# A change to a kernel

A Trainium2 kernel in raw Bass. Each change is traced through the code before it is run; then its result is given, and at the end why.

## The inputs

From the reference program:

~~~python
kernel_name = 'mk_decoder_preln_d1_seqx_r4_f136d1'
~~~

The reference program's inputs, by name, type and shape:

~~~text
x: float32 [4, 512, 256]
ctx_1024: float32 [4, 512, 256]
L0_attn_W_in: float32 [768, 256]
L0_attn_conv_w: float32 [384, 1, 4]
L0_attn_conv_b: float32 [384]
L0_attn_W_g: float32 [768, 384]
L0_attn_b_g: float32 [768]
L0_attn_forget_base: float32 [384]
L0_attn_W_out: float32 [256, 384]
L0_xattn_wq: float32 [256, 256]
L0_xattn_bq: float32 [256]
L0_xattn_wk: float32 [256, 256]
L0_xattn_bk: float32 [256]
L0_xattn_wv: float32 [256, 256]
L0_xattn_bv: float32 [256]
L0_xattn_wo: float32 [256, 256]
L0_xattn_bo: float32 [256]
L0_xattn_pos_bias: float32 [512, 512]
L0_xattn_gamma: float32 [256]
L0_xattn_beta: float32 [256]
L0_xattn_w1: float32 [256, 1024]
L0_xattn_b1: float32 [1024]
L0_xattn_w2: float32 [1024, 256]
L0_xattn_b2: float32 [256]
L0_ffn_wqkv: float32 [2, 256, 1536]
L0_ffn_q_scale: float32 [2, 64]
L0_ffn_k_scale: float32 [2, 64]
L0_ffn_wo: float32 [2, 512, 256]
L0_ffn_ln_g: float32 [2, 256]
L0_ffn_ln_b: float32 [2, 256]
L0_ffn_w1: float32 [2, 256, 1364]
L0_ffn_b1: float32 [2, 1364]
L0_ffn_w2: float32 [2, 682, 256]
L0_ffn_b2: float32 [2, 256]
~~~

## The kernel

This version passes the check below. Parts that the changes do not touch are left out, as marked.

~~~python
from contextlib import ExitStack
import concourse.bass as bass
from concourse import mybir
F32 = mybir.dt.float32
F32R = mybir.dt.float32r
ALU = mybir.AluOpType
ACT = mybir.ActivationFunctionType
AX_X = mybir.AxisListType.X
P = 128
NB, T, D = 4, 512, 256
TT = T // P
NT = NB * TT
KD = D // P
# ... lines 14 to 18 left out
LAYERS, HEADS, DH = 2, 8, 64
INNER = HEADS * DH
KI = INNER // P
# ... lines 22 to 25 left out
WM_PIECE = 356
WM_QUARTER = WM_PIECES * WM_PIECE
WIN_COLS, WG_COLS = KD * 2 * RH, KR * 2 * RH
W1_COLS, W2_COLS = KD * 2 * HID, KH * D
WM_COLS = NB * WM_QUARTER
HFULL = (KH - 1) * P
G_LAST = 64
L_LAST = 64
# ... lines 34 to 39 stand in the diff
BETA_EPS = 1e-6
FAR = 1e30
C_CONVW, C_CONVB, C_BG, C_FB = 0, 12, 15, 21
C_BQ, C_BK, C_BV, C_B1 = 24, 26, 28, 30
NCOL = 38
# ... lines 45 to 48 left out
def build(nc, x, ctx_in, cols_in, rows_in, w_in, w_gate, w_out, wq, wk, wv, wo_x, pos_bias,
          w1_x, w2_x, lcols_in, qk_scale, rope, wqkv, wo_l, wm_l, out):
    with ExitStack() as ctx:
        def sb(name, shape, dt=F32, stack=ctx):
            return stack.enter_context(nc.sbuf_tensor(name, shape, dt))
        def signals(names):
            return [ctx.enter_context(nc.semaphore(n)) for n in names.split()]
        bank = [ctx.enter_context(nc.psum_tensor(f"bank{i}", [P, 512], F32)) for i in range(8)]
        stream = sb("stream", [P, NT, D])
        cols = sb("cols", [P, NCOL])
        ident = sb("ident", [P, P])
        minus_half = sb("minus_half", [P, 2 * HEADS])
        mask = sb("mask", [P, 2 * P])
# ... lines 62 to 69 left out
        inner = sb("inner", [P, NT, D])
        w_stage = sb("w_stage", [P, KD * 3 * INNER])
# ... lines 72 to 74 left out
        wo_sb = sb("wo_sb", [P, KI, D])
# ... lines 76 to 87 left out
        emb = sb("emb", [P, NT, D], stack=st12)
# ... lines 89 to 135 left out
        wqkv_hi = sb("wqkv_hi", [P, KD, 3 * INNER], F32R)
        wqkv_lo = sb("wqkv_lo", [P, KD, 3 * INNER], F32R)
# ... lines 138 to 141 left out
        q_t = sb("q_t", [P, KI, P])
        squares = sb("squares", [P, 2, INNER])
        rot = sb("rot", [P, 4, INNER])
        wm_hi = sb("wm_hi", [P, WM_COLS], F32R)
        wm_lo = sb("wm_lo", [P, WM_COLS], F32R)
        q_tok = sb("q_tok", [P, 2, INNER])
        k_tok = sb("k_tok", [P, 2, INNER])
# ... lines 149 to 152 left out
        v_tok = sb("v_tok", [P, TT, INNER])
# ... lines 154 to 157 left out
        shifted = sb("shifted", [P, TT, P])
        h_t = sb("h_t", [P, KD, T])
        shifts = (shifted, squares[:, 0, :].rearrange("p (t c) -> p t c", c=P))
        st_att = ExitStack()
        rsum_heads = sb("rsum_heads", [P, HEADS, DH], stack=st_att)
# ... lines 163 to 171 stand in the diff
        hidden_lo = sb("hidden_lo", [P, KH - 1, T], F32R)
        (x0_in, xr_in, col_in, w1s_in, wg_in, aft_in, ctx_sem, pos_in, mlp_in) = signals(
            "x0_in xr_in col_in w1s_in wg_in aft_in ctx_sem pos_in mlp_in")
        (pool_ready, fb_step, fb_vec, ready_consts) = signals("pool_ready fb_step fb_vec ready_consts")
# ... lines 176 to 187 left out
        (c_zero, c_tab, c_xs, c_xt, c_xt_out, c_p, c_sq, c_v, c_ss, c_clip, c_rn, c_rq, c_rope, c_add,
         c_kn, c_t, c_kt, c_qt, c_qk, c_tt, c_ex, c_pt, c_pt_out, c_pv, c_ri, c_rb, c_rt, c_rt_out, c_ot_out,
         c_wo, c_res) = signals(
            "c_zero c_tab c_xs c_xt c_xt_out c_p c_sq c_v c_ss c_clip c_rn c_rq c_rope c_add c_kn c_t "
            "c_kt c_qt c_qk c_tt c_ex c_pt c_pt_out c_pv c_ri c_rb c_rt c_rt_out c_ot_out c_wo c_res")
# ... lines 193 to 207 left out
        tiles = lambda b: bass.ts(b, TT) if not isinstance(b, int) else slice(b * TT, (b + 1) * TT)
# ... lines 209 to 212 left out
        def wait_alone(engine, sem, value):
            engine.wait_ge(sem, value)
            if not isinstance(value, int):
                engine.nop(nofuse=True)
        @block.sync
        def _(sp):
# ... lines 219 to 224 left out
            sp.dma_start(stream[:, 2 * TT:NT, :], xv[:, 2 * TT:NT, :]).then_inc(xr_in, 16)
# ... lines 226 to 232 left out
            for i, src in enumerate((wq, wk, wv)):
                sp.dma_start(w_raw[:, i * KD * D:(i + 1) * KD * D], src.rearrange("p k n -> p (k n)"))\
# ... lines 235 to 237 left out
            sp.wait_ge(a_in, 6 * NB)
            sp.dma_start(emb[:, 0:NT - TT, :], cv[:, 0:NT - TT, :]).then_inc(ctx_sem, 16)
            sp.wait_ge(a_full, 6 * NB)
            sp.dma_start(emb[:, NT - TT:NT, :], cv[:, NT - TT:NT, :]).then_inc(ctx_last, 16)
# ... lines 242 to 247 stand in the diff
                sp.dma_start(wo_sb[:, :, :], wo_l[l]).then_inc(wo_in, 16)
            def load_mlp(l, b):
                sp.dma_start(w_stage[:, 0:WM_QUARTER], wm_l[l, :, b * WM_QUARTER:(b + 1) * WM_QUARTER])\
                    .then_inc(wm_in, 16)
            def stack_weights(l):
# ... lines 253 to 255 left out
                for row, src in ((0, hi[0:HLAST + 1, :]), (HLAST + 1, lo[0:FIT, :]), (L_LAST, hi[0:HLAST, :]),
                                 (L_LAST + HLAST, lo[FIT:HLAST, :]), (P - 1, lo[HLAST:HLAST + 1, :])):
                    sp.dma_start(dst[row:row + src.shape[0], :], src).then_inc(w2_stacked, 16)
            def stack_last(m):
                src = last_in[:, :].bitcast(F32)
                sp.wait_ge(d_hi, KH * m + 1)
                sp.dma_start(src[HLAST + 1:L_LAST, :], src[0:FIT, :]).then_inc(d_stacked, 16)
                sp.dma_start(src[L_LAST + HLAST:P - 1, :], src[FIT:HLAST, :]).then_inc(d_stacked, 16)
            def shift(l, b):
                m = l * NB + b
                dst = shifts[b % 2]
                sp.wait_ge(c_res, l * NT + b * TT + TT)
                if b == 1:
                    sp.wait_ge(c_ss, NT * (l + 1))
# ... lines 270 to 298 left out
        def _(pool):
            pool.memset(ident[:, :], 0.0).then_inc(pool_ready, 1)
            pool.memset(minus_half[:, :], -0.5).then_inc(pool_ready, 1)
            pool.memset(raw[:, :, 0:TAPS - 1], 0.0).then_inc(pool_ready, 1)
            pool.memset(mask[:, :], 0.0).then_inc(pool_ready, 1)
            pool.memset(quarter[:, :], 0.25 * (1.0 + BETA_EPS)).then_inc(pool_ready, 1)
            pool.wait_ge(pool_ready, 5)
            pool.affine_select(out=ident[:, :], in_=ident[:, :], compare_op=ALU.not_equal, fill=1.0, base=0,
                               pattern=[[-1, P]], channel_multiplier=1).then_inc(ready_consts, 1)
            pool.affine_select(out=mask[:, :], in_=mask[:, :], compare_op=ALU.is_ge, fill=FAR, base=P,
                               pattern=[[-1, 2 * P]], channel_multiplier=1).then_inc(pool_ready, 1)
            pool.wait_ge(pool_ready, 6)
            pool.affine_select(out=mask[:, :], in_=mask[:, :], compare_op=ALU.is_ge, fill=FAR, base=0,
                               pattern=[[1, 2 * P]], channel_multiplier=-1).then_inc(ready_consts, 1)
            def rstd_of(n):
                wait_alone(pool, n_aggr, 4 * n + 4)
                pool.tensor_scalar(var_eps[:, :], mean_var[:, :, 1], 1.0, LN_EPS, ALU.mult, ALU.add)\
# ... lines 316 to 318 left out
            def round_conv(b):
                for j in range(KR):
# ... lines 321 to 323 left out
                    pool.tensor_scalar(conv_hi[:, j, :], convs[b % 2][:, j, :], 1.0, 0.0, ALU.mult, ALU.add)\
# ... lines 325 to 334 left out
            for k in range(KR):
                raw_k = w_raw[:, WIN_COLS + k * 2 * RH:WIN_COLS + (k + 1) * 2 * RH]
                pool.tensor_scalar(w_gate_hi[:, k, :], raw_k, 1.0, 0.0, ALU.mult, ALU.add).then_inc(wg_hi, 1)
# ... lines 338 to 363 left out
            def add_b2(b):
# ... lines 365 to 367 left out
                pool.tensor_tensor(a_b2[:, :, :], a_tok[:, :, :],
                                   rows[:, R_B2:R_B2 + 1, :].to_broadcast([P, TT, D]), ALU.add).then_inc(b_ab2, 1)
# ... lines 370 to 379 left out
            for i, (hi, lo) in enumerate(pieces):
                pool.tensor_scalar(hi, raw_piece(i, hi), 1.0, 0.0, ALU.mult, ALU.add).then_inc(wx_hi, 1)
# ... lines 382 to 409 left out
            def copy_tile(n, tile, par, batch_done):
                pool.wait_ge(b_res, batch_done)
                if not (isinstance(n, int) and n < 2):
                    wait_alone(pool, c_xt, n - 1)
                pool.tensor_copy(x_tile[:, par, :], inner[:, tile, :]).then_inc(c_xs, 1)
            def rotate(n, par):
                for i, dst in enumerate((q_tok, k_tok)):
                    pool.wait_ge(c_rope, 6 * n + 3 * i + 3)
                    if not (isinstance(n, int) and n < 2):
                        pool.wait_ge(c_t, 2 * n - 2)
                    pool.tensor_tensor(dst[:, par, :], rot[:, 2 * i, :], rot[:, 2 * i + 1, :], ALU.add)\
                        .then_inc(c_add, 1)
            def spread_sums(n):
                pool.wait_ge(c_rt, n)
                wait_alone(pool, c_ri, n + 1)
                pool.tensor_copy(rsum_heads[:, :, :], row_rsum[:, :].unsqueeze(2).to_broadcast([P, HEADS, DH]))\
                    .then_inc(c_rb, 1)
            def rnorm(n, par):
                pool.wait_ge(c_ss, n + 1)
                if not (isinstance(n, int) and n == 0):
# ... lines 430 to 439 left out
            def split_mlp_weights(l, b, piece):
                m = l * NB + b
                src = w_stage[:, piece * WM_PIECE:(piece + 1) * WM_PIECE]
                dst = bass.ds(b * WM_QUARTER + piece * WM_PIECE, WM_PIECE)
                wait_alone(pool, wm_in, 16 * m + 16)
                pool.tensor_copy(wm_hi[:, dst], src).then_inc(wm_copied, 1)
                pool.wait_ge(wm_copied, WM_PIECES * m + piece + 1)
                pool.tensor_tensor(wm_lo[:, dst], src, wm_hi[:, dst].bitcast(F32), ALU.subtract)\
                    .then_inc(wm_split, 1)
            def zero_first(l):
                pool.wait_ge(c_ss, NT * (l + 1))
                pool.memset(shifts[1][0:1, 0, :], 0.0).then_inc(d_zero, 1)
            def last_columns(l):
                pool.wait_ge(wm_split, WM_PIECES * NB * (l + 1))
                for dst, src in ((w1_last_hi, wm_hi), (w1_last_lo, wm_lo)):
                    cols_of = src[:, 0:W1_COLS].bitcast(F32).rearrange("p (k n) -> p k n", k=KD)
                    pool.tensor_copy(dst[:, :, 0:HLAST], cols_of[:, :, HFULL:HID]).then_inc(w1_last, 1)
                    pool.tensor_copy(dst[:, :, G_LAST:G_LAST + HLAST], cols_of[:, :, HID + HFULL:2 * HID])\
                        .then_inc(w1_last, 1)
# ... lines 459 to 469 stand in the diff
                    split_mlp_weights(l, b, w - 1)
            def mlp_rstd(m):
                wait_alone(pool, d_aggr, 4 * m + 4)
                pool.tensor_scalar(var_eps[:, :], mean_var[:, :, 1], 1.0, LN_EPS, ALU.mult, ALU.add)\
# ... lines 474 to 498 left out
            for l in range(LAYERS):
                n0 = l * NT
# ... lines 501 to 511 left out
                if l < LAYERS - 1:
                    for w in range(3):
                        copy_tile(n0 + NT + w, w, w % 2, (l + 1) * NB + 1)
                    for w in range(2):
                        rotate(n0 + NT + w, w)
                        rnorm(n0 + NT + w, w)
            for b in range(NB):
                pool.wait_ge(b_res, NB * LAYERS + b + 1)
                pool.tensor_tensor(stream[:, tiles(b), :], stream[:, tiles(b), :], inner[:, tiles(b), :], ALU.add)\
                    .then_inc(out_sum, 1)
        @block.vector
        def _(dve):
# ... lines 524 to 529 left out
            def norm_apply(n, b, to_inner):
                dve.wait_ge(n_rstd, n + 1)
                for t in range(TT):
# ... lines 533 to 537 left out
                    elif t == TT - 1:
# ... lines 539 to 546 left out
            def conv_taps(b, j):
                dve.wait_ge(a_tap0, 3 * b + j + 1)
                for k in range(1, TAPS):
                    ins = dve.scalar_tensor_tensor(
                        convs[b % 2][:, j, :], raw[:, j, TAPS - 1 - k:TAPS - 1 - k + T],
                        cols[:, C_CONVW + TAPS * j + TAPS - 1 - k:C_CONVW + TAPS * j + TAPS - k],
                        convs[b % 2][:, j, :], ALU.mult, ALU.add)
# ... lines 554 to 567 left out
            def recurrence(b):
# ... lines 569 to 574 left out
                for j in range(KR):
                    dve.wait_ge(a_xs, 3 * b + j + 1)
                    dve.tensor_tensor_scan(scanned[:, j, :], alpha[:, j, :], th_in[:, j, :], 0.0, ALU.mult,
                                           ALU.add).then_inc(a_scan, 1)
# ... lines 579 to 591 left out
            def embed(b, n):
# ... lines 593 to 600 left out
                dve.tensor_tensor(normed[:, :, :], normed[:, :, :], emb[:, tiles(b), :], ALU.add).then_inc(b_emb, 1)
            def keys_values(b):
# ... lines 603 to 610 left out
                for m in range(KD):
                    dve.wait_ge(b_kmax, 4 * b + 2 + m + 1)
                    dve.tensor_scalar(kstat[:, m, 2:3], kstat[:, m, 1:2], cols[:, C_BK + m:C_BK + m + 1], None,
                                      ALU.add).then_inc(b_kbias, 1)
                for m in range(KD):
                    dve.wait_ge(b_full, 6 * b + 2 + m + 1)
                    dve.wait_ge(b_ek, 2 * b + m + 1)
                    dve.scalar_tensor_tensor(ekv[:, m, :], bank[4 + m][:, :], cols[:, C_BV + m:C_BV + m + 1],
                                             ek[:, m, :], ALU.add, ALU.mult).then_inc(b_ekv, 1)
# ... lines 620 to 630 left out
            def lstat(i, s, src, done, of):
                for t in range(TT):
                    dve.wait_ge(done, of + t // 2 + 1)
                    dve.bn_stats(lstats[:, s, t, :], src[:, t, :]).then_inc(l_stats, 1)
# ... lines 635 to 637 left out
            def norm_affine(i, s, src, dst, order, done):
# ... lines 639 to 643 left out
                for t in range(TT):
                    dve.wait_ge(l_mid, 4 * order + t + 1)
                    dve.scalar_tensor_tensor(dst[:, t, :], src[:, t, :], lrstd[:, s, t:t + 1], rows[:, R_BETA, :],
                                             ALU.mult, ALU.add).then_inc(done, 1)
# ... lines 648 to 688 left out
            dve.tensor_tensor(fb_tmp[:, 2, :], fb_tmp[:, 2, :], fb_tmp[:, 0, :], ALU.add).then_inc(fb_vec, 1)
# ... lines 690 to 773 left out
            def tables(l):
                for i in range(4):
                    s = qk_scale_sb[:, l, i // 2, :].unsqueeze(1)
                    sign = (-QK_SCALE, 1.0)[i // 2]
                    src = rope_sb[:, i, :, :]
                    dst = rope_l[:, i, :, :]
                    if i % 2:
                        for lo, other in ((0, DH // 2), (DH // 2, 0)):
                            dve.scalar_tensor_tensor(dst[:, :, lo:lo + DH // 2], src[:, :, lo:lo + DH // 2], sign,
                                                     s[:, :, other:other + DH // 2].to_broadcast([P, TT, DH // 2]),
                                                     ALU.mult, ALU.mult).then_inc(c_tab, 1)
                    else:
                        dve.scalar_tensor_tensor(dst, src, sign, s.to_broadcast([P, TT, DH]), ALU.mult, ALU.mult)\
                            .then_inc(c_tab, 1)
            def rope_products(n, w, i):
                src = bank[i][:, :].rearrange("p (h d) -> p h d", d=DH)
                dve.wait_ge(c_sq, 2 * n + i + 1)
                if not (isinstance(n, int) and n == 0):
                    dve.wait_ge(c_add, 2 * n - 1 + i)
                cos = rope_l[:, 2 * i, w:w + 1, :].to_broadcast([P, HEADS, DH])
                dve.tensor_tensor(rot[:, 2 * i, :].rearrange("p (h d) -> p h d", d=DH), src, cos, ALU.mult)\
                    .then_inc(c_rope, 1)
                rotated = rot[:, 2 * i + 1, :].rearrange("p (h d) -> p h d", d=DH)
                for lo, other in ((0, DH // 2), (DH // 2, 0)):
                    sin = rope_l[:, 2 * i + 1, w:w + 1, lo:lo + DH // 2].to_broadcast([P, HEADS, DH // 2])
                    dve.tensor_tensor(rotated[:, :, lo:lo + DH // 2], src[:, :, other:other + DH // 2], sin,
                                      ALU.mult).then_inc(c_rope, 1)
            def sum_squares(n):
                dve.wait_ge(c_sq, 2 * n + 2)
                dve.wait_ge(c_clip, n)
                dve.tensor_reduce(norms[:, 0, :], squares[:, :, :].rearrange("p i (h d) -> p (i h) d", d=DH), AX_X,
                                  ALU.add).then_inc(c_ss, 1)
            def norm_keys(n, par):
                dve.wait_ge(c_add, 2 * n + 2)
                dve.wait_ge(c_rn, n + 1)
                k = k_tok[:, par, :].rearrange("p (h d) -> p h d", d=DH)
# ... lines 810 to 824 stand in the diff
                dve.wait_ge(c_rb, n)
# ... lines 826 to 832 stand in the diff
                    .then_inc(c_ot_out, 1)
            def att_residual(n, tile):
# ... lines 835 to 859 stand in the diff
                    for i in range(TT):
                        mlp_stats(l * NB, 0, i, 0)
                elif w == 2:
                    mlp_norm(l * NB, 0, 0)
                else:
                    input_low(l * NB)
            def x_low(n, w, src):
                dve.wait_ge(c_xt_out, n + 1)
                columns = slice(w * P, (w + 1) * P)
                dve.tensor_tensor(x_lo[:, :].rearrange("p (c t) -> p c t", t=T + 1)[:, :, columns],
                                  src.rearrange("p (c t) -> p c t", t=P),
                                  x_hi[:, :].bitcast(F32).rearrange("p (c t) -> p c t", t=T + 1)[:, :, columns],
                                  ALU.subtract).then_inc(c_xt_lo, 1)
            def mlp_stats(m, b, t, par):
                dve.wait_ge(landed[par], 32 * (m // 2) + 32)
                for i, src in enumerate((inner[:, b * TT + t, 0:P], shifts[par][:, t, :])):
                    dve.bn_stats(stats[:, t, 6 * i:6 * i + 6], src).then_inc(d_stats, 1)
            def mlp_aggr(m):
                for t in range(TT):
                    wait_alone(dve, d_stats, 8 * m + 2 * t + 2)
                    dve.bn_aggr(mean_var[:, t, :], stats[:, t, :]).then_inc(d_aggr, 1)
            def mlp_norm(m, b, par):
                dve.wait_ge(d_rstd, m + 1)
                dve.wait_ge(d_tp, 2 * m)
                for t in range(TT):
                    for i, src in enumerate((inner[:, b * TT + t, 0:P], shifts[par][:, t, :])):
                        dve.tensor_scalar(normed[:, t, i * P:(i + 1) * P], src, mean_var[:, t, 0:1],
# ... lines 887 to 892 left out
            def split_qkv(l, i):
                for k in range(KD):
                    part = slice(i * INNER, (i + 1) * INNER)
                    dve.wait_ge(wq_hi, 6 * l + 2 * i + k + 1)
                    dve.tensor_tensor(wqkv_lo[:, k, part], w_stage[:, :].rearrange("p (k n) -> p k n", k=KD)[:, k, part],
                                      wqkv_hi[:, k, part].bitcast(F32), ALU.subtract).then_inc(wq_lo, 1)
            def ahead(l, step):
                n0 = l * NT
                if step == 0:
                    tables(l)
                elif step == 1:
                    split_qkv(l, 0)
                elif step == 2:
# ... lines 906 to 908 left out
                elif step == 3:
                    split_qkv(l, 2)
                elif step == 4:
                    dve.wait_ge(c_tab, 6 * l + 6)
                    rope_products(n0, 0, 0)
                elif step == 5:
                    rope_products(n0, 0, 1)
                    sum_squares(n0)
                elif step == 6:
                    norm_keys(n0, 0)
                    rope_products(n0 + 1, 1, 0)
                elif step == 7:
                    rope_products(n0 + 1, 1, 1)
                    sum_squares(n0 + 1)
                else:
                    x_low(n0 + 2, 2, bank[1][:, 0:D])
            def mlp(m, b, l, nxt, par):
# ... lines 926 to 933 left out
                for i, j in enumerate(CHUNKS):
# ... lines 935 to 938 left out
                    dve.scalar_tensor_tensor(hidden[0:r, i % 2, :], up[0:r, :],
                                             lcols[0:r, l, L_B1A + j:L_B1A + j + 1], hidden[0:r, i % 2, :], ALU.add,
# ... lines 941 to 1002 left out
        def _(act):
            def transposed_out(b):
                for c in range(KD):
                    act.wait_ge(a_tp, 2 * b + c + 1)
                    act.activation(t_hi[:, c, :], bank[c][:, :], ACT.Copy).then_inc(a_tp_out, 1)
            def taps(b):
# ... lines 1009 to 1013 left out
                for j in range(KR):
                    src = bank[2 + j % 4]
# ... lines 1016 to 1028 left out
            for half in (1, 0):
                for k in range(KD):
                    part = slice(half * RH, (half + 1) * RH)
                    act.activation(w_in_hi[:, k, part], w_raw[:, 0:WIN_COLS].rearrange("p (k n) -> p k n", k=KD)[:, k, part],
                                   ACT.Copy).then_inc(win_hi, 1)
# ... lines 1034 to 1039 left out
            act.activation(fb_tmp[:, 1, :], fb_tmp[:, 0, :], ACT.Exp, scale=-1.0).then_inc(fb_step, 1)
# ... lines 1041 to 1074 left out
            for t in range(TT):
                act.activation(ew[:, t, :], ew[:, t, :], ACT.Exp, bias=ew_stat[:, t, 1:2]).then_inc(e_exp, 1)
            gates(NB - 1)
            betas(NB - 1)
            def bias_transposed(j):
                act.wait_ge(e_tp, j + 1)
                act.activation(ew_t[:, j, :], bank[6 + j % 2][:, :], ACT.Copy).then_inc(e_tp_out, 1)
            def transposed_emb(b):
                for c in range(KD):
                    act.wait_ge(b_tp, 2 * b + c + 1)
                    act.activation(t_hi[:, c, :], bank[c][:, :], ACT.Copy).then_inc(b_tp_out, 1)
            def exps(b):
                for m in range(KD):
                    act.wait_ge(b_kbias, 2 * b + m + 1)
                    act.activation(ek[:, m, :], bank[2 + m][:, :], ACT.Exp, bias=kstat[:, m, 2:3]).then_inc(b_ek, 1)
                    if m:
                        exp_q(b, 0)
            def exp_q(b, m):
                act.wait_ge(b_full, 6 * b + 4 + m + 1)
                act.activation(eq[:, m, :], bank[m][:, :], ACT.Exp, bias=minus_bq[:, m:m + 1], scale=-1.0)\
                    .then_inc(b_eq, 1)
            def by_token(b):
                for i, dst in enumerate((ek_tok, ek_tok, ekv_tok, ekv_tok)):
                    h = i % 2
                    act.wait_ge(b_tk, 4 * b + i + 1)
                    act.activation(dst[:, 2 * h:2 * h + 2, :],
                                   bank[2 + (2 + i) % 4][:, :].rearrange("p (t d) -> p t d", t=2), ACT.Copy)\
                        .then_inc(b_tk_out, 1)
            def a_transposed(b):
                for c in range(KD):
                    act.wait_ge(b_ta, 2 * b + c + 1)
                    act.activation(a_hi[:, c, :], bank[2 + c][:, :], ACT.Copy).then_inc(b_ta_out, 1)
# ... lines 1107 to 1116 left out
            exps(0)
# ... lines 1118 to 1120 left out
            def mixing(b, norm2):
                exps(b + 1)
# ... lines 1123 to 1133 left out
            def x_transposed(n, w, src):
                act.wait_ge(c_xt, n + 1)
                act.activation(x_hi[:, :].rearrange("p (c t) -> p c t", t=T + 1)[:, :, w * P:(w + 1) * P],
                               src.rearrange("p (c t) -> p c t", t=P), ACT.Copy)\
# ... lines 1138 to 1142 left out
            def values(n, w):
                act.wait_ge(c_p, 3 * n + 3)
                act.activation(v_tok[:, w, :], bank[0][:, :], ACT.Copy).then_inc(c_v, 1)
            def keys(n, w):
                act.wait_ge(c_t, 2 * n + 1)
                act.activation(k_t[:, :, w * P:(w + 1) * P], bank[2][:, :].rearrange("p (c t) -> p c t", t=P),
                               ACT.Copy).then_inc(c_kt, 1)
            def queries(n):
                act.wait_ge(c_t, 2 * n + 2)
                act.activation(q_t[:, :, :], bank[2][:, :].rearrange("p (c t) -> p c t", t=P), ACT.Copy)\
                    .then_inc(c_qt, 1)
            def exps(n, w, i):
# ... lines 1155 to 1208 stand in the diff
                for c in range(KD):
                    act.wait_ge(d_tp, 2 * m + c + 1)
                    act.activation(h_t[:, c, :], bank[c][:, :], ACT.Identity, bias=lcols[:, l, L_B + c:L_B + c + 1],
                                   scale=lcols[:, l, L_G + c:L_G + c + 1]).then_inc(d_tp_out, 1)
            def mlp_rounded(m):
                for c in range(KD):
                    act.wait_ge(d_tp_out, 2 * m + c + 1)
                    act.activation(t_hi[:, c, :], h_t[:, c, :], ACT.Copy).then_inc(d_in_hi, 1)
            def round_qkv(l, i):
                act.wait_ge(wqkv_in, 16 * l + 16)
                for k in range(KD):
                    part = slice(i * INNER, (i + 1) * INNER)
                    act.activation(wqkv_hi[:, k, part], w_stage[:, :].rearrange("p (k n) -> p k n", k=KD)[:, k, part],
                                   ACT.Copy).then_inc(wq_hi, 1)
            def ahead(l, step):
                n0 = l * NT
# ... lines 1225 to 1229 left out
                elif step < 5:
# ... lines 1231 to 1233 left out
                elif step == 5:
                    values(n0, 0)
                    square(n0 + 1, 0)
                    square(n0 + 1, 1)
                    values(n0 + 1, 1)
# ... lines 1239 to 1242 left out
            def mlp(m, l, nxt):
                for i, j in enumerate(CHUNKS):
# ... lines 1245 to 1252 left out
                    act.activation(hi[0:r, :], hidden[0:r, i % 2, :], ACT.Copy).then_inc(d_hi, 1)
# ... lines 1254 to 1258 left out
                elif l < LAYERS - 1:
# ... lines 1260 to 1265 left out
            for l in range(LAYERS):
                n0 = l * NT
# ... lines 1268 to 1272 left out
                for w in range(1, TT):
                    window(n0 + NT - TT + w, w, l, True, w < 3, w < 2, False)
                sums_transposed(n0 + NT - 1)
# ... lines 1276 to 1279 left out
        def _(pe):
            def product(out, terms, first=True, last=True):
                for i, (stationary, moving) in enumerate(terms):
                    ins = pe.matmul(out, stationary, moving, start=(first and i == 0),
                                    stop=(last and i == len(terms) - 1))
                return ins
            def transpose_in(b):
                pe.wait_ge(n_norm, 4 * b + 4)
                for c in range(KD):
                    for t in range(TT):
                        ins = pe.transpose(bank[c][:, t * P:(t + 1) * P], normed[:, t, c * P:(c + 1) * P],
                                           ident[:, :])
# ... lines 1292 to 1389 left out
            def keys_by_token(b):
                for i in range(4):
                    src, h = (ek, ekv)[i // 2], i % 2
# ... lines 1393 to 1422 left out
            def transpose_a(b, last=False):
                pe.wait_ge(a_out, TT * b + TT)
                for c in range(KD):
                    if not last:
                        pe.wait_ge(b_ek, 2 * (b + 1) + c + 1)
                    for t in range(TT):
                        ins = pe.transpose(bank[2 + c][:, t * P:(t + 1) * P], a_tok[:, t, c * P:(c + 1) * P],
                                           ident[:, :])
                    ins.then_inc(b_ta, 1)
            def mlp_up_x(b, nxt):
                pe.wait_ge(b_ta_lo, 2 * b + 2)
                for c in range(KF):
                    if c >= 4:
                        pe.wait_ge(b_relu, KF * b + c - 3)
                    elif nxt and c < 2:
# ... lines 1438 to 1486 left out
            def transpose_x(n, par, dst, free):
# ... lines 1488 to 1490 left out
                for c in range(KD):
                    ins = pe.transpose(dst[:, c * P:(c + 1) * P], x_tile[:, par, c * P:(c + 1) * P], ident[:, :])
                ins.then_inc(c_xt, 1)
            def qkv(n, w, i):
                if i == 0:
                    pe.wait_ge(c_xt_lo, n + 1)
                    pe.wait_ge(c_v, n)
                elif i == 1:
                    pe.wait_ge(c_rope, 6 * n)
                else:
                    pe.wait_ge(c_rope, 6 * n + 3)
                product(bank[i % 2][:, :], [
                    (x[:, k * T + w * P:k * T + (w + 1) * P], m[:, k, i * INNER:(i + 1) * INNER])
                    for k in range(KD)
                    for x, m in ((x_hi, wqkv_hi), (x_hi, wqkv_lo), (x_lo, wqkv_hi))]).then_inc(c_p, 1)
            def transpose_k(n, par, free):
                for sem, v in free:
                    pe.wait_ge(sem, v)
                pe.wait_ge(c_kn, n + 1)
                for c in range(KI):
                    ins = pe.transpose(bank[2][:, c * P:(c + 1) * P], k_tok[:, par, c * P:(c + 1) * P], ident[:, :])
                ins.then_inc(c_t, 1)
            def transpose_q(n, par):
                pe.wait_ge(c_kt, n + 1)
                pe.wait_ge(c_rq, n + 1)
# ... lines 1516 to 1601 stand in the diff
                    for t in range(TT):
                        ins = pe.transpose(bank[c][:, t * P:(t + 1) * P], normed[:, t, c * P:(c + 1) * P],
                                           ident[:, :])
                    ins.then_inc(d_tp, 1)
# ... lines 1606 to 1608 left out
            def mlp_up(m, i):
# ... lines 1610 to 1616 left out
                for g, c0 in enumerate((HID, 0)):
                    if i == 2:
                        pe.wait_ge(d_full, KH * m + 1)
                    elif i > 2:
# ... lines 1621 to 1642 left out
            def ahead(l, step):
                n0 = l * NT
# ... lines 1645 to 1647 left out
                elif step <= 6:
# ... lines 1649 to 1653 left out
                    qkv(n0 + w, w, i)
# ... lines 1655 to 1658 left out
            def mlp(m, l, nxt):
                also = not nxt and l < LAYERS - 1
                for j in range(KH):
                    if j == 1:
                        pe.wait_ge(c_res, NT * (l + 1))
# ... lines 1664 to 1685 left out
            for l in range(LAYERS):
                n0 = l * NT
# ... lines 1688 to 1692 left out
                    pe.wait_ge(b_res, NB * (l + 1))
                window(n0, 0, l, False, True, True, True)
                with pe.Fori(0, NB - 1) as b:
                    for w in range(1, TT + 1):
# ... lines 1697 to 1705 stand in the diff
                pe.wait_ge(c_pt_out, 4 * NT * (l + 1))
                with pe.Fori(0, NB - 1) as b:
                    mlp(l * NB + b, l, True)
                mlp(l * NB + NB - 1, l, False)
# ... lines 1710 to 1714 left out
def kernel(**inputs):
# ... lines 1716 to 1736 left out
    half = np.arange(0, DH, 2, dtype=f32)
    pos = np.arange(T, dtype=f32)
    inv_freq = (f32(1.0) / f32(10000.0) ** (half / f32(DH))).astype(f32)
    freqs = pos[:, None] * inv_freq[None, :]
    freqs = np.concatenate([freqs, freqs], axis=-1)
    base = (half + f32(0.4 * DH)) / f32(1.4 * DH)
# ... lines 1743 to 1774 left out
~~~

## The check

Each version is built for the chip and then run in the instruction-level simulator with its race detector on. The run must end, and the outputs must be finite and agree with the reference within bounds. A version can fail by a data race, a semaphore race, a deadlock, NaN or inf, wrong values, a read of memory that it has not written, or a refusal by the build. The simulator fills memory that was never written with NaN and refuses most reads of bytes that still belong to an earlier tile.

## Change 1, to the kernel above

~~~diff
--- before.py
+++ after.py
@@ -34,6 +34,7 @@
 FIT = L_LAST - HLAST - 1
 CHUNKS = (KH - 1,) + tuple(range(KH - 1))
 W1_GROUPS = 2 * KH - 1
+SCORES = (6, 4)
 BAND = 64
 QK_SCALE = 8.0
 LN_EPS = 1e-5
@@ -163,9 +164,11 @@
         rsum_t = sb("rsum_t", [P, INNER], stack=st_att)
         o_t = sb("o_t", [P, KI, P], stack=st_att)
         k_t = sb("k_t", [P, KI, T], stack=st_att)
-        scores = sb("scores", [P, 2, 2, 2 * P], stack=st_att)
-        probs = sb("probs", [P, 2, 2, 2 * P], stack=st_att)
+        probs = sb("probs", [P, KI, 2, 2 * P], stack=st_att)
         probs_t = sb("probs_t", [P, 2, 4, P], stack=st_att)
+        probs_t_far = w_stage[:, 2 * KD * INNER:4 * KD * INNER // 2 + 2 * 4 * P].rearrange(
+            "p (i c t) -> p i c t", i=2, t=P)
+        probs_ts = [(probs_t, probs_t_far)[i // 2][:, i % 2, :, :] for i in range(KI)]
         st_att.close()
         hidden = sb("hidden", [P, 2, T])
         hidden_hi = sb("hidden_hi", [P, KH - 1, T], F32R)
@@ -242,6 +245,8 @@
             sp.wait_ge(a_xs0, 3 * NB)
             sp.dma_start(w_2[:, :, :], w2_x).then_inc(mlp_in, 16)
             def load_att(l):
+                if l:
+                    sp.wait_ge(c_pv, l * NT)
                 sp.dma_start(w_stage[:, :], wqkv[l].rearrange("p k n -> p (k n)")).then_inc(wqkv_in, 16)
                 if l:
                     sp.wait_ge(c_wo, l * NT)
@@ -459,11 +464,11 @@
             def window(n, t, w, l, b, two, three):
                 if three:
                     copy_tile(n + 3, t + 3, (w + 3) % 2, l * NB + b + 1 if w == 0 else l * NB + b + 2)
+                spread_sums(n)
                 if two:
                     rotate(n + 2, w % 2)
                 elif w == 2:
                     mlp_rstd(l * NB)
-                spread_sums(n)
                 if two:
                     rnorm(n + 2, w % 2)
                 if w:
@@ -810,15 +815,11 @@
                 dve.tensor_tensor(k, k, norms[:, 2, HEADS:2 * HEADS].unsqueeze(2).to_broadcast([P, HEADS, DH]),
                                   ALU.mult).then_inc(c_kn, 1)
             def masked(n, w, i, first=False):
-                u = 4 * n + i
                 nk = 2 * P if w else P
-                if not (isinstance(u, int) and u < 2):
-                    dve.wait_ge(c_ex, 2 * u - 2)
                 wait_alone(dve, c_qk, 2 * n + i // 2 + 1)
                 for e in range(2):
-                    dve.tensor_tensor_reduce(scores[:, i % 2, e, 0:nk],
-                                             bank[6 + e][:, (i % 2) * 2 * P:(i % 2) * 2 * P + nk],
-                                             mask[:, 2 * P - nk:2 * P], 1.0, FAR, ALU.add, ALU.min,
+                    logits = bank[SCORES[i // 2] + e][:, (i % 2) * 2 * P:(i % 2) * 2 * P + nk]
+                    dve.tensor_tensor_reduce(logits, logits, mask[:, 2 * P - nk:2 * P], 1.0, FAR, ALU.add, ALU.min,
                                              row_min[:, w % 2, 2 * i + e:2 * i + e + 1]).then_inc(c_tt, 1)
             def invert_sums(n, w):
                 dve.wait_ge(c_ex, 8 * n + 8)
@@ -826,7 +827,7 @@
                 dve.reciprocal(row_rsum[:, :], row_sum[:, w % 2, :]).then_inc(c_ri, 1)
             def normalise(n):
                 dve.wait_ge(c_rt_out, n + 1)
-                dve.wait_ge(c_pv, 2 * n + 2)
+                dve.wait_ge(c_pv, n + 1)
                 if not (isinstance(n, int) and n == 0):
                     dve.wait_ge(c_wo, n)
                 dve.tensor_tensor(o_t[:, :, :].rearrange("p c t -> p (c t)"), bank[3][:, :], rsum_t[:, :], ALU.mult)\
@@ -835,25 +836,21 @@
                 dve.wait_ge(c_wo, n + 1)
                 dve.tensor_tensor(inner[:, tile, :], inner[:, tile, :], bank[2][:, 0:D], ALU.add).then_inc(c_res, 1)
             def window(n, t, w, l, prev, one, two, three):
-                masked(n, w, 0)
-                masked(n, w, 1)
-                if two:
-                    rope_products(n + 2, (w + 2) % TT, 0)
-                elif w == 2:
-                    mlp_aggr(l * NB)
+                for i in range(KI):
+                    masked(n, w, i)
                 if prev:
                     normalise(n - 1)
                 if one:
                     norm_keys(n + 1, (w + 1) % 2)
-                masked(n, w, 2)
-                masked(n, w, 3)
+                invert_sums(n, w)
+                if two:
+                    rope_products(n + 2, (w + 2) % TT, 0)
+                    rope_products(n + 2, (w + 2) % TT, 1)
+                    sum_squares(n + 2)
+                elif w == 2:
+                    mlp_aggr(l * NB)
                 if prev:
                     att_residual(n - 1, t - 1)
-                if two:
-                    rope_products(n + 2, (w + 2) % TT, 1)
-                invert_sums(n, w)
-                if two:
-                    sum_squares(n + 2)
                 if three:
                     x_low(n + 3, (w + 3) % TT, bank[1][:, 0:D])
                 elif w == 1:
@@ -1155,54 +1152,52 @@
                 u = 4 * n + i
                 nk = 2 * P if w else P
                 act.wait_ge(c_tt, 2 * u + 2)
-                if not (isinstance(n, int) and n == 0 and i < 2):
-                    act.wait_ge(c_pt, u - 1)
+                if not (isinstance(n, int) and n == 0):
+                    act.wait_ge(c_pt, u - KI + 1)
                 for e in range(2):
                     h = 2 * i + e
-                    act.activation(probs[:, i % 2, e, 0:nk], scores[:, i % 2, e, 0:nk], ACT.Exp,
+                    logits = bank[SCORES[i // 2] + e][:, (i % 2) * 2 * P:(i % 2) * 2 * P + nk]
+                    act.activation(probs[:, i, e, 0:nk], logits, ACT.Exp,
                                    bias=row_min[:, w % 2, h:h + 1], scale=-1.0,
                                    accum_out=row_sum[:, w % 2, h:h + 1]).then_inc(c_ex, 1)
             def probs_transposed(n, w, i):
                 u = 4 * n + i
+                src = bank[SCORES[i // 2] + i % 2][:, :].rearrange("p (c t) -> p c t", t=P)
                 act.wait_ge(c_pt, u + 1)
-                if not (isinstance(n, int) and n == 0 and i < 2):
-                    act.wait_ge(c_pv, 2 * n + i // 2)
+                if not (isinstance(n, int) and n == 0):
+                    act.wait_ge(c_pv, n)
                 if w:
-                    act.activation(probs_t[:, i % 2, :, :], bank[4 + i % 2][:, :].rearrange("p (c t) -> p c t", t=P),
-                                   ACT.Copy).then_inc(c_pt_out, 1)
+                    act.activation(probs_ts[i], src, ACT.Copy).then_inc(c_pt_out, 1)
                 else:
-                    act.activation(probs_t[:, i % 2, 0:4:2, :],
-                                   bank[4 + i % 2][:, :].rearrange("p (c t) -> p c t", t=P)[:, 0:4:2, :],
-                                   ACT.Copy).then_inc(c_pt_out, 1)
+                    act.activation(probs_ts[i][:, 0:4:2, :], src[:, 0:4:2, :], ACT.Copy).then_inc(c_pt_out, 1)
             def sums_transposed(n):
                 act.wait_ge(c_rt, n + 1)
                 act.wait_ge(c_ot_out, n)
                 act.activation(rsum_t[:, :], bank[2][:, :], ACT.Copy).then_inc(c_rt_out, 1)
             def window(n, w, l, prev, one, two, three):
+                exps(n, w, 0)
+                exps(n, w, 1)
                 if prev:
                     sums_transposed(n - 1)
+                exps(n, w, 2)
+                exps(n, w, 3)
                 if two:
                     square(n + 2, 0)
-                exps(n, w, 0)
-                exps(n, w, 1)
-                if two:
                     square(n + 2, 1)
-                probs_transposed(n, w, 0)
-                probs_transposed(n, w, 1)
-                exps(n, w, 2)
                 if one:
                     keys(n + 1, (w + 1) % TT)
                 else:
                     mlp_scaled(l * NB, l)
-                exps(n, w, 3)
+                probs_transposed(n, w, 0)
                 if one:
                     queries(n + 1)
+                probs_transposed(n, w, 1)
+                probs_transposed(n, w, 2)
+                probs_transposed(n, w, 3)
+                if two:
+                    values(n + 2, (w + 2) % TT)
                 if three:
                     x_transposed(n + 3, (w + 3) % TT, bank[1][:, 0:D])
-                probs_transposed(n, w, 2)
-                if two:
-                    values(n + 2, (w + 2) % TT)
-                probs_transposed(n, w, 3)
                 if not one:
                     mlp_rounded(l * NB)
             def mlp_scaled(m, l):
@@ -1516,86 +1511,80 @@
                 for c in range(KI):
                     ins = pe.transpose(bank[2][:, c * P:(c + 1) * P], q_tok[:, par, c * P:(c + 1) * P], ident[:, :])
                 ins.then_inc(c_t, 1)
-            def score_pairs(n, w, g):
-                if g == 0:
-                    pe.wait_ge(c_qt, n + 1)
-                if not (isinstance(n, int) and n == 0 and g == 0):
-                    pe.wait_ge(c_tt, 8 * n + 4 * g)
+            def score_pairs(n, w):
+                pe.wait_ge(c_qt, n + 1)
                 k0 = max(w - 1, 0) * P
                 nk = (w + 1) * P - k0
-                for i in (2 * g, 2 * g + 1):
+                for i in range(KI):
+                    if i % 2 == 0 and not (isinstance(n, int) and n == 0):
+                        pe.wait_ge(c_pt_out, 4 * n - 2 + i)
                     for e in range(2):
                         half = slice(e * DH, (e + 1) * DH)
-                        ins = pe.matmul(bank[6 + e][:, (i % 2) * 2 * P:(i % 2) * 2 * P + nk], q_t[half, i, :],
-                                        k_t[half, i, k0:(w + 1) * P], start=True, stop=True)
-                ins.then_inc(c_qk, 1)
+                        ins = pe.matmul(bank[SCORES[i // 2] + e][:, (i % 2) * 2 * P:(i % 2) * 2 * P + nk],
+                                        q_t[half, i, :], k_t[half, i, k0:(w + 1) * P], start=True, stop=True)
+                    if i % 2:
+                        ins.then_inc(c_qk, 1)
             def transpose_probs(n, w, i):
-                u = 4 * n + i
-                pe.wait_ge(c_ex, 2 * u + 2)
-                if not (isinstance(n, int) and n == 0 and i < 2):
-                    pe.wait_ge(c_pt_out, u - 1)
+                pe.wait_ge(c_ex, 8 * n + 4 * (i // 2) + 4)
                 for e in range(2):
                     for k in range(2 if w else 1):
-                        ins = pe.transpose(bank[4 + i % 2][:, (2 * e + k) * P:(2 * e + k + 1) * P],
-                                           probs[:, i % 2, e, k * P:(k + 1) * P], ident[:, :])
+                        ins = pe.transpose(bank[SCORES[i // 2] + i % 2][:, (2 * e + k) * P:(2 * e + k + 1) * P],
+                                           probs[:, i, e, k * P:(k + 1) * P], ident[:, :])
                 ins.then_inc(c_pt, 1)
-            def weigh_values(n, w, g):
-                pe.wait_ge(c_pt_out, 4 * n + 2 * g + 2)
-                if g == 0:
-                    pe.wait_ge(c_v, n + 1)
-                    pe.wait_ge(c_ot_out, n)
+            def weigh_values(n, w):
+                pe.wait_ge(c_pt_out, 4 * n + 4)
+                pe.wait_ge(c_v, n + 1)
+                pe.wait_ge(c_ot_out, n)
                 nk = 2 if w else 1
-                for i in (2 * g, 2 * g + 1):
+                for i in range(KI):
                     for k in range(nk):
                         for e in range(2):
                             h = 2 * i + e
                             ins = pe.matmul(bank[3][e * DH:(e + 1) * DH, i * P:(i + 1) * P],
                                             v_tok[:, w - nk + 1 + k, h * DH:(h + 1) * DH],
-                                            probs_t[:, i % 2, 2 * e + k, :], start=(k == 0), stop=(k == nk - 1))
+                                            probs_ts[i][:, 2 * e + k, :], start=(k == 0), stop=(k == nk - 1))
                 ins.then_inc(c_pv, 1)
-            def transpose_sums(n, last=False):
+            def transpose_sums(n):
                 pe.wait_ge(c_rb, n + 1)
-                if not last:
-                    pe.wait_ge(c_qt, n + 2)
+                if not (isinstance(n, int) and n == 0):
+                    pe.wait_ge(c_res, n)
                 for i in range(KI):
                     ins = pe.transpose(bank[2][:, i * P:(i + 1) * P],
                                        rsum_heads[:, 2 * i:2 * i + 2, :].rearrange("p e d -> p (e d)"), ident[:, :])
                 ins.then_inc(c_rt, 1)
-            def project_o(n):
+            def project_o(n, last=False):
                 pe.wait_ge(c_ot_out, n + 1)
+                if not last:
+                    pe.wait_ge(c_qt, n + 2)
                 for k in range(KI):
                     ins = pe.matmul(bank[2][:, 0:D], o_t[:, k, :], wo_sb[:, k, :], start=(k == 0), stop=(k == KI - 1))
                 ins.then_inc(c_wo, 1)
             def window(n, w, l, prev, one, two, three):
-                score_pairs(n, w, 0)
+                score_pairs(n, w)
                 if prev:
                     transpose_sums(n - 1)
+                    weigh_values(n - 1, (w - 1) % TT)
                 if two:
                     qkv(n + 2, (w + 2) % TT, 0)
-                if prev:
-                    weigh_values(n - 1, (w - 1) % TT, 1)
-                score_pairs(n, w, 1)
-                if two:
                     qkv(n + 2, (w + 2) % TT, 1)
-                transpose_probs(n, w, 0)
-                transpose_probs(n, w, 1)
-                if prev:
-                    project_o(n - 1)
-                weigh_values(n, w, 0)
                 if one:
-                    transpose_k(n + 1, (w + 1) % 2, [(c_res, n)] if prev else [])
+                    transpose_k(n + 1, (w + 1) % 2, [(c_rt_out, n)] if prev else [])
                 else:
                     pe.wait_ge(c_v, NT * (l + 1))
                     pe.wait_ge(c_rope, 6 * NT * (l + 1))
                     transpose_mlp(l * NB)
-                if two:
-                    qkv(n + 2, (w + 2) % TT, 2)
+                transpose_probs(n, w, 0)
+                transpose_probs(n, w, 1)
                 if one:
                     transpose_q(n + 1, (w + 1) % 2)
                 transpose_probs(n, w, 2)
+                transpose_probs(n, w, 3)
+                if two:
+                    qkv(n + 2, (w + 2) % TT, 2)
                 if three:
                     transpose_x(n + 3, (w + 3) % 2, bank[1][:, 0:D], [(c_rope, 6 * (n + 2) + 6)])
-                transpose_probs(n, w, 3)
+                if prev:
+                    project_o(n - 1)
             def transpose_mlp(m):
                 pe.wait_ge(d_norm, 8 * m + 8)
                 for c in range(KD):
@@ -1697,9 +1686,9 @@
                         window(n0 + b * TT + w, w % TT, l, True, True, True, True)
                 for w in range(1, TT):
                     window(n0 + NT - TT + w, w, l, True, w < 3, w < 2, False)
-                transpose_sums(n0 + NT - 1, True)
-                weigh_values(n0 + NT - 1, TT - 1, 1)
-                project_o(n0 + NT - 1)
+                transpose_sums(n0 + NT - 1)
+                weigh_values(n0 + NT - 1, TT - 1)
+                project_o(n0 + NT - 1, True)
                 pe.wait_ge(wm_split, WM_PIECES * NB * (l + 1))
                 pe.wait_ge(w1_last, 4 * (l + 1))
                 pe.wait_ge(w2_stacked, 80 * (l + 1))
~~~

### Trace

1. Hunks in order.
 - `SCORES = (6, 4)`: PSUM bank pairs 6,7 and 4,5.
 - SBUF: `scores` goes; `probs` becomes [P,4,2,256]; `probs_t_far` views `w_stage`; `probs_ts` lists four views.
 - sync `load_att`: new wait `c_pv >= l*NT`.
 - pool `window`: `spread_sums(n)` moves ahead of `rotate`.
 - DVE `masked`: works in place in PSUM; its `c_ex` wait is gone. `normalise` waits `c_pv >= n+1`; `window` is reordered.
 - ACT `exps` reads PSUM; `probs_transposed` reads the score banks and writes `probs_ts`; `window` is reordered.
 - PE: `score_pairs`, `transpose_probs`, `weigh_values`, `transpose_sums`, `project_o` and `window` are rewritten; `c_pv` becomes one increment per n; the `c_qt` wait moves from `transpose_sums` to `project_o`; bank 2 is shared in a new order.
 - The PE tail calls follow.

2. Space and shapes. `scores` plus `probs` held 4 KiB + 4 KiB per partition; the new `probs` is 4*2*256*4 = 8 KiB. The later `hidden` tensors keep their overlay. `probs_t_far` is columns 2048 to 2048+1024 = 3072, and `w_stage` has 2*3*512 = 3072 columns. With i=2 and t=128, c is 4. The view fits exactly.

3. Does `w_stage` still hold needed weights when ACT writes the far half? DVE's `split_qkv(l, 2)` reads it ahead of `masked` on the same FIFO queue, and ACT's first far write waits on `c_pt`, which needs `c_ex`, which needs `c_tt` from that later DVE work. The reload for l=1 waits `c_pv >= 16`, that is all 16 `weigh_values` of layer 0. `load_mlp` writes 0:WM_QUARTER; `WM_PIECES` is not printed, but `split_mlp_weights(l, b, w - 1)` points to three pieces, so 1068 columns, below 2048. Closed as far as the printed lines go.

4. Operands. `tensor_tensor_reduce` takes one PSUM tensor (`logits`) and one SBUF tensor (`mask`) and writes fp32 into PSUM. The Trainium skill's PSUM page allows VectorE one PSUM tensor input and 4-byte writes. Legal.

5. Score banks between PE and its readers. `score_pairs(n)` at i=0 waits `c_pt_out >= 4n-2` (pairs 0,1 of n-1 evacuated, banks 6,7) and at i=2 waits 4n (banks 4,5). `transpose_probs` for i=0,1 waits `c_ex >= 8n+4`, so both exponentials in banks 6,7 are finished before the transposes overwrite them; for i=2,3 it waits 8n+8. These pairs close.

6. DVE against ACT inside one score bank. For n=0, DVE `masked(0,0,0)` raises `c_tt` to 2 after touching banks 6 and 7, columns 0:128. ACT `exps(0,0,0)` waits `c_tt >= 2` and reads bank 6. DVE goes on at once to `masked(0,0,1)`, whose only wait, `c_qk >= 1`, is already met, and reads and writes bank 6 from column 256. What orders the two? ACT needs nothing from pair 1 and DVE has lost its `c_ex` wait, so nothing does. The Trainium skill's PSUM page says two engines in one bank and quadrant collide even on disjoint columns. Formerly ACT read `scores` in SBUF. This is a bank conflict, repeated for pairs 2,3 in banks 4,5. The untouched `rope_products` waits `c_sq` before reading a bank that ACT only reads too, an ordering of just this kind.

7. Bank 2 in PE `window(n)`: `transpose_sums(n-1)`, `transpose_k(n+1)`, `transpose_q(n+1)`, `project_o(n-1)`.
 - `transpose_sums(n-1)` waits `c_res >= n-1`, so the residual read of n-2 is done; `score_pairs` already waited `c_qt >= n+1`, so queries(n) are out.
 - `transpose_k(n+1)` waits `c_rt_out >= n`: the sums are out.
 - `transpose_q(n+1)` waits `c_kt >= n+2`: the keys are out.
 - `project_o(n-1)` must follow ACT's `queries(n+1)`, which reads all of bank 2.

8. Does `project_o` close that last one? It executes `pe.wait_ge(c_qt, n + 2)` with its own argument n-1, hence `c_qt >= n+1`. Each `queries(k)` brings `c_qt` to k+1, so n+1 is `queries(n)`, already seen in `score_pairs(n)`. `queries(n+1)` brings n+2. At n=1: `project_o(0)` waits 2, while `queries(2)` brings 3.

9. Could another wait cover it? After `transpose_q`, PE waits `c_ex >= 8n+8` (ACT work queued before `queries`), `c_rope >= 6(n+2)+3` for `qkv(...,2)`, `c_rope >= 6(n+2)+6` for `transpose_x`, and `c_ot_out >= n`. The DVE rope chain rests on `c_sq`, `c_add` and `invert_sums`; ACT issues `square` before `keys` and `queries`. None of these depends on `queries(n+1)`. Lines 1488-1490 of `transpose_x` are left out; its printed `free` list has only `c_rope`, and its pool copy waits an earlier `c_xt`. So PE's matmul into `bank[2][:, 0:D]` and ACT's read of the same bytes for `q_t` are unordered. PE and ACT are independent processors. This is a true byte overlap, at every window with `prev` and `one`: n=1, a middle n=7, and up to n=14 in layer 0. In the last window (n=15) there is no `transpose_q`, and the tail passes `last=True`.

10. Deadlock check for a middle n.
 - PE `weigh_values(n-1)` needs `c_pt_out` 4n and `c_v` n, both from ACT's previous window.
 - DVE `invert_sums(n)` needs `c_ex` 8n+8; ACT's four `exps` need only `masked(n)`, and `sums_transposed(n-1)` needs `c_rt` n, early in PE's window.
 - Pool `spread_sums(n)` needs `c_ri` n+1; the DVE steps before it need `rotate(n+1)` and `rnorm(n+1)`, issued one pool window earlier.
 - `qkv(n+2,2)` needs DVE's first rope products, which need `square(n+2,0)`, ahead of `values`.
 No cycle appears. The new sync wait is followed by a stricter `c_wo >= l*NT`.

11. Weighing. Two unordered pairs remain: ACT against DVE in one score bank, from n=0, and PE against ACT on the same bytes of bank 2, from n=1. The first is met earliest if banks are judged whole; the second stands on byte overlap alone. If timing let `project_o` run first, queries would come out wrong, but a race detector reports the missing order before any comparison. The forecast is a data race.

Verdict before the run: it fails with a data race (chance of passing: 4 in 100).

### Result

The version failed with a data race.

~~~text
PsumBankConflict: PSUM bank conflict (core 0): Activation READ(bank6) and the earlier DVE WRITE(bank6) both use PSUM bank 6, partitions 0-31, and nothing orders them: the earlier instruction is DVE instruction #513 and engine Activation is only synchronized with DVE instructions through #512.
Prior Instruction I-2279 : DVE TENSOR_TENSOR_REDUCE_ADD_MIN wait:S[c_qk]>=1 out=[dt.float32@bank6_set+256:[[512, 128], [1, 128]], dt.float32@row_min_set+2:[[16, 128], [1, 1]]] in=[dt.float32@bank6_set+256:[[512, 128], [1, 128]], dt.float32@mask_set+128:[[256, 128], [1, 128]], 1000000000000000000000000000000, 1] isa_opcode=174 verify=True op_name=TENSOR_TENSOR_REDUCE_ADD_MIN rd1_en=True subdim=0 shape=CustomDveShape.TTSS imm2=0.0 row=1 perf_max=0 stateful=False 
Current Instruction I-4129 : ACT Activation wait:S[c_tt]>=2 out=[dt.float32@probs_set:[[2048, 128], [1, 128]], dt.float32@row_sum_set:[[16, 128], [1, 1]]] in=[dt.float32@bank6_set:[[512, 128], [1, 128]], dt.float32@row_min_set:[[16, 128], [1, 1]], -1, 0] func=ActivationFunctionType.Exp  update:S[c_ex]++1
~~~

## Trying a fix

Step 6 holds: DVE instruction #513, masked pair 1 at bank6+256, needs only c_qk>=1, while Activation's exponential of pair 0 waits c_tt>=2, reaching DVE only through #512. Steps 8 and 9 also hold and need repair: project_o waits one query count too low.

~~~diff
--- before.py
+++ after.py
@@ -1152,5 +1152,5 @@
                 u = 4 * n + i
                 nk = 2 * P if w else P
-                act.wait_ge(c_tt, 2 * u + 2)
+                act.wait_ge(c_tt, 8 * n + 4 * (i // 2) + 4)
                 if not (isinstance(n, int) and n == 0):
                     act.wait_ge(c_pt, u - KI + 1)
@@ -1556,5 +1556,5 @@
                 pe.wait_ge(c_ot_out, n + 1)
                 if not last:
-                    pe.wait_ge(c_qt, n + 2)
+                    pe.wait_ge(c_qt, n + 3)
                 for k in range(KI):
                     ins = pe.matmul(bank[2][:, 0:D], o_t[:, k, :], wo_sb[:, k, :], start=(k == 0), stop=(k == KI - 1))
@@ -1585,5 +1585,5 @@
                     transpose_x(n + 3, (w + 3) % 2, bank[1][:, 0:D], [(c_rope, 6 * (n + 2) + 6)])
                 if prev:
-                    project_o(n - 1)
+                    project_o(n - 1, not one)
             def transpose_mlp(m):
                 pe.wait_ge(d_norm, 8 * m + 8)
~~~

Counts 8n+4 and 8n+8 put both masked pairs of a bank set before its first exponential. In project_o(n-1) the new count is n+2, which queries(n+1) supplies before its matmul; window 15 skips it, since count 17 would deadlock. masked needs only c_qk, and queries(n+1) needs transposes PE queued earlier, so no cycle appears. The main risk is an older user of banks 4 and 5 in left-out lines, now met earlier by score_pairs. Chance of passing: 80 in 100.

The patched version passed the check.

The run confirms that the three lines together pass; it tested no hunk alone, so the `c_qt` hunk is not proven by a run, and the patched version was not run on a chip. The patch cures both missing orders and keeps the in-place scores. It gives up ACT's exponential of pair 0 or 2 overlapping DVE's mask of pair 1 or 3, and `project_o(n-1)` overlapping `queries(n+1)`.

## Why change 1 failed

The Trainium skill's PSUM page judges two engines by bank and quadrant, not by address. Before the change ACT read `scores` in SBUF, and DVE alone read the score banks. On a chip an overlap in time could raise `PSUM_COLLISION` and give ACT wrong reads.

The second fault's rule: a write to a bank must be ordered after the last reader on another engine, by a direct wait or by a chain of waits. Here a wait for `c_qt` n+2 gives that order. Formerly `project_o(n-1)` ran before the key and query transposes.

The trace in hindsight. The forecast of the trace was right, and step 6 decided it.

Step 10 has two false details. The first is `c_pt_out` 4n and `c_v` n "both from ACT's previous window". `values(n + 2, ...)` stands in window n, so `c_v` n comes from window n-3 in the loop. The second is that ACT's four `exps` "need only `masked(n)`": for n above 0 each also waits `c_pt >= u - KI + 1`, which PE's previous window brings. The no-cycle finding is unhurt, and the patched version ran to its end.

Steps 8 and 9 found a second unordered pair, which the first run did not reach. The patched version mends it together with the first, so no run shows it by itself; it rests on the printed counts and on the left-out lines of `transpose_x` holding no wait that covers it.

Step 3 inferred `WM_PIECES` from a printed call, since its value is not printed.

To carry over. When an intermediate moves from SBUF to in-place PSUM, check each access against every read or write by another engine in the same bank and quadrant, not only in the same columns. Each such pair needs an order, by a direct wait or by a chain of waits. When a wait moves to another function, recompute its value with that function's argument and new position.
